# Extra PSUM banks for the attention score heads of the last group

A Trainium2 kernel in raw Bass, reviewed for correctness before it was run.

## The reference

~~~python
import numpy as np
import jax
import jax.numpy as jnp
def _softmax(x, axis=-1):
    return jax.nn.softmax(x, axis=axis)
def _gelu(x):
    return jax.nn.gelu(x, approximate=True)
def _silu(x):
    return jax.nn.silu(x)
def _sigmoid(x):
    return jax.nn.sigmoid(x)
def _layernorm(x, axis=-1, eps=1e-05):
    m = jnp.mean(x, axis=axis, keepdims=True)
    v = jnp.var(x, axis=axis, keepdims=True)
    return (x - m) / jnp.sqrt(v + eps)
def _scatter_add(tgt, idx, src, axis=0):
    return tgt.at[idx].add(src)
def _segment_sum(src, seg, n):
    return jax.ops.segment_sum(src, seg, n)
kernel_name = 'mk_macaron_d1_jaxref_r8_8198d4'
def setup_inputs(seed: int=0):
    np.random.seed(seed)
    _w = jnp.asarray
    def _L0_attn_setup():
        import jax, jax.numpy as jnp
        import numpy as np
        EMBED_DIM = 256
        NUM_HEADS = 32
        NUM_KV_HEADS = 8
        HEAD_DIM = EMBED_DIM // NUM_HEADS
        KV_REPEAT = NUM_HEADS // NUM_KV_HEADS
        ROPE_BASE = 10000.0
        def rotate_half(x):
            x_even = x[..., ::2]
            x_odd = x[..., 1::2]
            return jnp.stack((-x_odd, x_even), axis=-1).reshape(x.shape)
        def rope_cos_sin(seq_len, dtype, start_pos=0):
            inv_freq = 1.0 / ROPE_BASE ** (jnp.arange(0, HEAD_DIM, 2, dtype=jnp.float32) / HEAD_DIM)
            pos = jnp.arange(start_pos, start_pos + seq_len, dtype=jnp.float32)
            freqs = jnp.outer(pos, inv_freq)
            cos = jnp.repeat(jnp.cos(freqs), 2, axis=-1).astype(dtype)
            sin = jnp.repeat(jnp.sin(freqs), 2, axis=-1).astype(dtype)
            return (cos[None, None], sin[None, None])
        key = jax.random.key(seed)
        ks = jax.random.split(key, 5)
        s = 0.02
        x = jax.random.normal(ks[0], (2, 256, EMBED_DIM), dtype=jnp.float32)
        Wq = jax.random.normal(ks[1], (EMBED_DIM, EMBED_DIM), dtype=jnp.float32) * s
        Wk = jax.random.normal(ks[2], (EMBED_DIM, NUM_KV_HEADS * HEAD_DIM), dtype=jnp.float32) * s
        Wv = jax.random.normal(ks[3], (EMBED_DIM, NUM_KV_HEADS * HEAD_DIM), dtype=jnp.float32) * s
        Wo = jax.random.normal(ks[4], (EMBED_DIM, EMBED_DIM), dtype=jnp.float32) * s
        return {'x': x, 'Wq': Wq, 'bq': jnp.zeros((EMBED_DIM,), jnp.float32), 'Wk': Wk, 'bk': jnp.zeros((NUM_KV_HEADS * HEAD_DIM,), jnp.float32), 'Wv': Wv, 'bv': jnp.zeros((NUM_KV_HEADS * HEAD_DIM,), jnp.float32), 'Wo': Wo, 'bo': jnp.zeros((EMBED_DIM,), jnp.float32)}
    _L0_attn_in = _L0_attn_setup()
    def _L0_ffn_setup():
        import jax, jax.numpy as jnp
        import numpy as np
        def _sparsify_2to4(h):
            B, S, I = h.shape
            g = h.reshape(B, S, I // 4, 4)
            a = jnp.abs(g)
            _, idx = jax.lax.top_k(a, 2)
            pos = jnp.arange(4)
            mask = (pos == idx[..., 0:1]) | (pos == idx[..., 1:2])
            return (g * mask.astype(g.dtype)).reshape(B, S, I)
        key = jax.random.key(seed)
        k1, k2, k3, k4 = jax.random.split(key, 4)
        B, S, H, I = (4, 256, 256, 1024)
        x = jax.random.normal(k1, (B, S, H), dtype=jnp.float32)
        w_gate = jax.random.normal(k2, (H, I), dtype=jnp.float32) / np.sqrt(H)
        w_up = jax.random.normal(k3, (H, I), dtype=jnp.float32) / np.sqrt(H)
        w_down = jax.random.normal(k4, (I, H), dtype=jnp.float32) / np.sqrt(I)
        return {'x': x, 'w_gate': w_gate, 'w_up': w_up, 'w_down': w_down}
    _L0_ffn_in = _L0_ffn_setup()
    _d = {'L0_attn_x': _L0_attn_in['x'], 'L0_attn_Wq': _L0_attn_in['Wq'], 'L0_attn_bq': _L0_attn_in['bq'], 'L0_attn_Wk': _L0_attn_in['Wk'], 'L0_attn_bk': _L0_attn_in['bk'], 'L0_attn_Wv': _L0_attn_in['Wv'], 'L0_attn_bv': _L0_attn_in['bv'], 'L0_attn_Wo': _L0_attn_in['Wo'], 'L0_attn_bo': _L0_attn_in['bo'], 'L0_ffn_w_gate': _L0_ffn_in['w_gate'], 'L0_ffn_w_up': _L0_ffn_in['w_up'], 'L0_ffn_w_down': _L0_ffn_in['w_down']}
    _x0 = _d['L0_attn_x']
    _d['L0_attn_x'] = jax.random.normal(jax.random.fold_in(jax.random.key(seed), 1), (2, 1024, 256), dtype=_x0.dtype)
    del _x0
    return _d
def reference(L0_attn_x, L0_attn_Wq, L0_attn_bq, L0_attn_Wk, L0_attn_bk, L0_attn_Wv, L0_attn_bv, L0_attn_Wo, L0_attn_bo, L0_ffn_w_gate, L0_ffn_w_up, L0_ffn_w_down):
    def _L0_attn_ref(x, Wq, bq, Wk, bk, Wv, bv, Wo, bo):
        import jax, jax.numpy as jnp
        import numpy as np
        EMBED_DIM = 256
        NUM_HEADS = 32
        NUM_KV_HEADS = 8
        HEAD_DIM = EMBED_DIM // NUM_HEADS
        KV_REPEAT = NUM_HEADS // NUM_KV_HEADS
        ROPE_BASE = 10000.0
        def rotate_half(x):
            x_even = x[..., ::2]
            x_odd = x[..., 1::2]
            return jnp.stack((-x_odd, x_even), axis=-1).reshape(x.shape)
        def rope_cos_sin(seq_len, dtype, start_pos=0):
            inv_freq = 1.0 / ROPE_BASE ** (jnp.arange(0, HEAD_DIM, 2, dtype=jnp.float32) / HEAD_DIM)
            pos = jnp.arange(start_pos, start_pos + seq_len, dtype=jnp.float32)
            freqs = jnp.outer(pos, inv_freq)
            cos = jnp.repeat(jnp.cos(freqs), 2, axis=-1).astype(dtype)
            sin = jnp.repeat(jnp.sin(freqs), 2, axis=-1).astype(dtype)
            return (cos[None, None], sin[None, None])
        B, T, C = x.shape
        q = (x @ Wq + bq).reshape(B, T, NUM_HEADS, HEAD_DIM).transpose(0, 2, 1, 3)
        k = (x @ Wk + bk).reshape(B, T, NUM_KV_HEADS, HEAD_DIM).transpose(0, 2, 1, 3)
        v = (x @ Wv + bv).reshape(B, T, NUM_KV_HEADS, HEAD_DIM).transpose(0, 2, 1, 3)
        cos, sin = rope_cos_sin(T, q.dtype, start_pos=0)
        q = q * cos + rotate_half(q) * sin
        k = k * cos + rotate_half(k) * sin
        k_rep = jnp.repeat(k, KV_REPEAT, axis=1)
        v_rep = jnp.repeat(v, KV_REPEAT, axis=1)
        scale = np.sqrt(HEAD_DIM).astype(np.float32)
        scores = jnp.einsum('bhqd,bhkd->bhqk', q, k_rep) / scale
        qpos = jnp.arange(T)[:, None]
        kpos = jnp.arange(T)[None, :]
        scores = jnp.where((kpos > qpos)[None, None], -jnp.inf, scores)
        attn = jax.nn.softmax(scores, axis=-1)
        out = jnp.einsum('bhqk,bhkd->bhqd', attn, v_rep)
        out = out.transpose(0, 2, 1, 3).reshape(B, T, C)
        return out @ Wo + bo
    def _L0_ffn_ref(x, w_gate, w_up, w_down):
        import jax, jax.numpy as jnp
        import numpy as np
        def _sparsify_2to4(h):
            B, S, I = h.shape
            g = h.reshape(B, S, I // 4, 4)
            a = jnp.abs(g)
            _, idx = jax.lax.top_k(a, 2)
            pos = jnp.arange(4)
            mask = (pos == idx[..., 0:1]) | (pos == idx[..., 1:2])
            return (g * mask.astype(g.dtype)).reshape(B, S, I)
        h = jax.nn.silu(jnp.einsum('bsh,hi->bsi', x, w_gate)) * jnp.einsum('bsh,hi->bsi', x, w_up)
        h_sparse = _sparsify_2to4(h)
        return jnp.einsum('bsi,ih->bsh', h_sparse, w_down)
    x = L0_attn_x
    x = x + 0.5 * _L0_ffn_ref(_layernorm(x, axis=-1), L0_ffn_w_gate, L0_ffn_w_up, L0_ffn_w_down)
    x = x + _L0_attn_ref(_layernorm(x, axis=-1), L0_attn_Wq, L0_attn_bq, L0_attn_Wk, L0_attn_bk, L0_attn_Wv, L0_attn_bv, L0_attn_Wo, L0_attn_bo)
    x = x + 0.5 * _L0_ffn_ref(_layernorm(x, axis=-1), L0_ffn_w_gate, L0_ffn_w_up, L0_ffn_w_down)
    return x
_drawn_inputs = setup_inputs
def setup_inputs(seed=0):
    import zlib
    import numpy as np
    out = dict(_drawn_inputs(seed))
    spreads = {'L0_attn_bq': (0.0, 0.8),
     'L0_attn_bk': (0.0, 0.8),
     'L0_attn_bv': (0.0, 0.285),
     'L0_attn_bo': (0.0, 0.1)}
    factors = {'L0_attn_Wq': 8.0, 'L0_attn_Wk': 8.0, 'L0_attn_Wv': 5.52}
    for name, (base, spread) in spreads.items():
        noise = np.random.default_rng([zlib.crc32(name.encode()), seed]).standard_normal(out[name].shape)
        drawn = base * np.exp(spread * noise) if base else spread * noise
        out[name] = jnp.asarray(drawn.astype(out[name].dtype))
    for name, factor in factors.items():
        out[name] = (out[name] * factor).astype(out[name].dtype)
    return out
~~~

## The kernel before

This version passed the check below.

Parts that the change does not touch are left out, as marked.

~~~python
import concourse.bass as bass
from concourse import mybir
from collections import namedtuple
from contextlib import ExitStack
F32 = mybir.dt.float32
F32R = mybir.dt.float32r
BF16 = mybir.dt.bfloat16
ALU = mybir.AluOpType
ACT = mybir.ActivationFunctionType
P = 128
EPS = 1e-5
ROPE_BASE = 10000.0
MASKED = -1.0e30
LOWEST = -3.0e38
def wait_apart(engine, sem, value, passed):
    engine.wait_ge(sem, value)
    engine.sem_inc(passed, 1)
def make_identity(pool, ident, signal):
    pool.memset(ident[:], 0.0).then_inc(signal, 1)
    pool.wait_ge(signal, 1)
    pool.affine_select(out=ident[:], in_=ident[:], compare_op=ALU.not_equal, fill=1.0, base=0,
                       pattern=[[-1, P]], channel_multiplier=1).then_inc(signal, 1)
# ... lines 23 to 64 left out
def banks(nc, groups):
    with ExitStack() as listed:
        return [[listed.enter_context(nc.psum_tensor(name, shape, F32)) for name, shape in group] for group in groups]
class NormedChunks:
    def __init__(self, nc, ctx, tag, x, ident, N, keep_all=False, region=None, xt_ps=None):
# ... lines 70 to 74 left out
        TPC, C, KT = self.TPC, self.C, self.KT
        def sb(name, shape, dt):
            if region is not None:
                return region.take(f"{tag}_{name}", shape, dt)
            return ctx.enter_context(nc.sbuf_tensor(f"{tag}_{name}", shape, dt))
        def sem(name):
            return ctx.enter_context(nc.semaphore(f"{tag}_{name}"))
# ... lines 82 to 90 left out
        self.xt_ps = xt_ps if xt_ps is not None else ctx.enter_context(nc.psum_tensor(f"{tag}_xt_ps", [P, KT, N], F32))
# ... lines 92 to 158 left out
class WeightLoads:
    def __init__(self, nc, ctx, tag, loads):
        self.loads = loads
        self.loaded = [ctx.enter_context(nc.semaphore(f"{tag}_loaded{n}")) for n in range(len(loads))]
        self.hi_ready = ctx.enter_context(nc.semaphore(f"{tag}_w_hi_ready"))
        self.ready = ctx.enter_context(nc.semaphore(f"{tag}_w_ready"))
# ... lines 165 to 178 left out
def ffn_programs(nc, ctx, tag, x, weights, tiles, first_loads=None, out_rows=None, joined=None, follower=None):
    _, TILES, C = x.shape
    KT = C // P
    wg, wu, wd = weights
    BLKS = wd[0].shape[1]
    J = 4
    N = 512
    TPC = N // P
    CHUNKS = TILES // TPC
    SPARSIFY_STEPS = 10
    HALVES = 2
    TPH = TPC // HALVES
    LAST = (CHUNKS * BLKS - 1) * J
# ... lines 192 to 194 left out
    def sem(name):
        return ctx.enter_context(nc.semaphore(f"{tag}_{name}"))
# ... lines 197 to 228 left out
    def tensor(pe):
        def gate_up(c, blk, j, first):
# ... lines 231 to 242 left out
            else:
                for w, ps in zip((wg, wu), gu[i]):
                    for k in range(KT):
                        last = normed.products(pe, c, k, [[part[:, k, blk, j, :] for part in w]], [ps[:]],
                                               first_use=(blk == 0 and j == 0 and w is wg))
                    last.then_inc(gate_done if w is wg else up_done, 1)
        def down_tile(blk, j, t):
            rows = slice(t * P, (t + 1) * P)
# ... lines 251 to 270 left out
        def last_down():
            for half in range(HALVES):
                for j in range(J):
                    pe.wait_ge(hi_ready, LAST + half * J + j + 1)
                    pe.wait_ge(lo_ready, LAST + half * J + j + 1)
                    for t in range(half * TPH, (half + 1) * TPH):
                        down_tile(BLKS - 1, j, t)
# ... lines 278 to 315 left out
    def scalar(act):
# ... lines 317 to 321 left out
        def last_high_part(half, j):
            act.wait_ge(hs_ready, LAST + half * J + j + 1)
            cols = slice(half * TPH * P, (half + 1) * TPH * P)
            act.activation(hs_hi[:, BLKS - 1, j, cols], hs[:, j, cols], ACT.Copy).then_inc(hi_ready, 1)
# ... lines 326 to 360 left out
        if follower:
            act.wait_ge(w_loads.ready, len(w_loads.loads))
            follower.high_weights(act)
        for c in range(1, CHUNKS - 1):
# ... lines 365 to 372 left out
    def vector(dve):
# ... lines 374 to 408 left out
        def low_part(blk, j):
            dve.wait_ge(hi_ready, LAST - J + j + 1)
            dve.tensor_tensor(hs_lo[:, blk, j, :], hs[:, j, :], hs_hi[:, blk, j, :].bitcast(F32), ALU.subtract).then_inc(lo_ready, 1)
        def last_keep(half, j):
# ... lines 413 to 417 left out
        def last_low_part(half, j):
            dve.wait_ge(hi_ready, LAST + half * J + j + 1)
            cols = slice(half * TPH * P, (half + 1) * TPH * P)
            dve.tensor_tensor(hs_lo[:, BLKS - 1, j, cols], hs[:, j, cols], hs_hi[:, BLKS - 1, j, cols].bitcast(F32),
# ... lines 422 to 497 left out
    def gpsimd(pool):
# ... lines 499 to 506 left out
        if first_loads:
            make_identity(pool, normed.ident, x_loads.ident_ready)
            pool.wait_ge(x_loads.ident_ready, 2)
            pool.tensor_copy(x_loads.ident_bf[:], normed.ident[:]).then_inc(x_loads.ident_ready, 1)
        if not joined:
            normed.inverse_deviation(pool, 0)
# ... lines 513 to 520 left out
    def sync(sp):
# ... lines 522 to 535 left out
        if follower:
            sp.wait_ge(w_loads.ready, len(w_loads.loads))
    return Programs(tensor, scalar, vector, gpsimd, sync)
def qkv_programs(nc, ctx, x, normed, FIRST, w_raw, raw_loaded, bias_cols, bv_row, cos_t, sin_t, q_rows, k_rows, v, group_rows, region, qk_ps, hooks):
    N = 512
    B_T = x.shape[1] * P
    CHUNKS = B_T // N
    QM = 2
    UNITS = QM + 1
    _, KVH, _, HD = v.shape
    KV = KVH * HD
    def sb(name, shape, dt):
        return region.take(f"qkv_{name}", shape, dt)
    def sem(name):
        return ctx.enter_context(nc.semaphore(f"qkv_{name}"))
    TPC, KT = normed.TPC, normed.KT
# ... lines 552 to 554 left out
    T = group_rows.T
# ... lines 556 to 577 left out
    PARTS = 2
# ... lines 579 to 707 left out
    def sync(sp):
# ... lines 709 to 722 left out
        FIRST_BATCH = T // N
        for c in range(FIRST_BATCH):
            store(c)
        group_rows.wait_stored(sp, FIRST_BATCH)
        sp.wait_ge(group_rows.filled, 2)
        group_rows.load_m(sp, 0)
        for c in range(FIRST_BATCH, CHUNKS):
            store(c)
            if c == FIRST_BATCH:
                group_rows.copy_s(sp, 0)
                sp.wait_ge(group_rows.filled, 4)
                group_rows.load_m(sp, 1)
    def banks_free(pe, bank):
        if bank == "m":
            pe.wait_ge(v_ready, CHUNKS)
# ... lines 738 to 741 left out
class GroupRows:
    LOADS = 2
    LANE = 64
    def __init__(self, nc, ctx, region, q_rows, k_rows, T, HD):
        HEADS, KVH = q_rows.shape[0] // HD, k_rows.shape[0] // HD
# ... lines 747 to 756 left out
        self.filled = ctx.enter_context(nc.semaphore("rows_filled"))
        self.s_loaded = [ctx.enter_context(nc.semaphore(f"s_loaded{e}")) for e in range(2)]
        self.m_loaded = [ctx.enter_context(nc.semaphore(f"m_loaded{e}")) for e in range(2)]
        self.stored = [[ctx.enter_context(nc.semaphore(f"rows_stored{u}_{part}")) for part in range(2)] for u in range(3)]
# ... lines 761 to 780 left out
class Output:
    def __init__(self, nc, ctx, late, hole, x, wo_rows, inverse_rows, KVH, QPK, HD, T, N, y_banks):
        self.x, self.wo_rows, self.KVH, self.QPK, self.HD, self.T, self.N = x, wo_rows, KVH, QPK, HD, T, N
        _, TILES, C = x.shape
# ... lines 785 to 788 left out
        KT = self.KT
        assert QPK * 32 == P and KT == 2 and TILES * P == 2 * T
        tokens = TILES * P
        def sem(name):
            return ctx.enter_context(nc.semaphore(f"out_{name}"))
# ... lines 794 to 869 left out
    def split(self, pool, n):
        b, k, qc = self.EARLY[n]
        chunks = len([c for c in self.EARLY if c[0] == b])
        pool.wait_ge(self.spread_done[b], 16 * chunks)
        cols = self.columns(b, qc)
# ... lines 875 to 901 left out
    def project(self, pe, pair):
        b, qc = divmod(pair // 2, self.QC)
        if pair == 0:
            pe.wait_ge(self.wo_lo_ready, 1)
        pe.wait_ge(self.lo_ready, len(self.EARLY) if b else self.KT * (qc + 1))
        if b == 1:
            pe.wait_ge(self.last_lo_ready, qc + 1)
        if pair >= 2:
            pe.wait_ge(self.y_added, pair - 1)
        for half in range(2):
            rows = slice((2 * pair + half) * P, (2 * pair + half + 1) * P)
            n = 0
            for k in range(self.KT):
                for at, wo in ((self.at_hi, self.wo[0]), (self.at_hi, self.wo[1]), (self.at_lo, self.wo[0])):
                    last = pe.matmul(self.y_ps[pair % 2][:, half, :], at[:, k, rows], wo[:, k, :],
                                     start=(half == 0 and n == 0), stop=(n == 3 * self.KT - 1), skip_group_check=True)
                    n += 1
        last.then_inc(self.y_done, 1)
    def add(self, dve, pair, x_biased):
        dve.wait_ge(x_biased, 2 * pair + 2)
        dve.wait_ge(self.y_done, pair + 1)
        rows = self.x[:, 2 * pair:2 * pair + 2, :].rearrange("p t c -> p (t c)")
        dve.tensor_tensor(rows, self.y_ps[pair % 2][:].rearrange("p t c -> p (t c)"), rows, ALU.add).then_inc(self.y_added, 1)
def attention_programs(nc, ctx, group_rows, v, region, s_ps, m_ps, o_ps, output, normed, ident_bf, x, bo_row, T, HD, earlier):
    q, k, m_loaded = group_rows.q, group_rows.k, group_rows.m_loaded
    s_lane, m_lane = group_rows.s_lane, group_rows.m_lane
    ROWS = group_rows.ROWS
    SHIFT = 2
    KVH = v.shape[1]
    B = x.shape[1] * P // T
    GROUPS = B * KVH
    QPK = group_rows.QPK
    KB = T // P
    N = 512
    QC = T // N
    TPC = N // P
    SCALE = 1.0 / float(HD) ** 0.5
    assert QPK == 4 and QC == 2 and GROUPS % 2 == 0 and ROWS + SHIFT <= group_rows.LANE
    S_UNITS = []
    for qc in range(QC):
        full = [(kb, 0, N, 0) for kb in range(TPC * qc)]
        ends = [(TPC * qc + i, i * P, N - i * P, i * P) for i in range(TPC)]
        joined = (ends[3][0], ends[3][1], P, 0)
        S_UNITS += [(qc, [piece]) for piece in full + ends[:1]] + [(qc, [ends[2]]), (qc, [ends[1], joined])]
    SU = len(S_UNITS)
    SPAN = [slice(min(at for *_, at in pieces), N) for _, pieces in S_UNITS]
    MASKS = [[at for kb, _, _, at in pieces if kb >= TPC * qc] for qc, pieces in S_UNITS]
    DIAGONAL = [u for u in range(SU) if MASKS[u]]
    CHUNK_FIRST = [[q for q, _ in S_UNITS].index(qc) for qc in range(QC)]
    CHUNK_LAST = [first - 1 for first in CHUNK_FIRST[1:]] + [SU - 1]
    M_UNITS = [(t, h, kc, min(N, (t + 1) * P - kc * N)) for t in range(KB) for kc in range(t // TPC + 1)
               for h in range(QPK)]
    MU = len(M_UNITS)
    MU_HALF = TPC * QPK
    def fills(half):
# ... lines 957 to 960 left out
        shared = [three_one[0], twos[0], *three_one[1:3], twos[1], three_one[3]]
        narrow, count = len(shared), len(whole) + len(shared)
        for i in range(count):
            turn = i * narrow // count != (i + 1) * narrow // count
            yield (shared if turn else whole).pop(0)
    M_FILLS = [*fills(M_UNITS[:MU_HALF]), *fills(M_UNITS[MU_HALF:])]
    M_UNITS = [unit for fill in M_FILLS for unit in fill]
    FILL_AT = [i for i, fill in enumerate(M_FILLS) for _ in fill]
    FILL_FIRST = [FILL_AT.index(i) for i in range(len(M_FILLS))]
    FILL_LAST = [first + len(fill) - 1 for first, fill in zip(FILL_FIRST, M_FILLS)]
    COLUMNS = [slice(0, unit[3]) if unit is fill[0] else slice(N - unit[3], N) for fill in M_FILLS for unit in fill]
    assert len(M_UNITS) == MU and all(sum(unit[3] for unit in fill) == N for fill in M_FILLS)
    AHEAD = 2
    M_BANKS = 4
    S_BANKS = 3
    LAST = GROUPS - 1
    ORDER = ("smmmssvsmsmmsmvsmstmmsmssmvmsssmm"
             "mmsmvmsmsmsmvsmsmsmvsmsmmsvsmssms"
             "msmmmsmmsvssmmmsmvssmmmmtssmsmvsmm")
    FIRST_MAXIMA = 16
    FIRST_TURNS = (26, 11)
    LEAD_IN = 1
    FIRST_HEADS = (AHEAD + LEAD_IN) * QPK
    assert [ORDER.count(kind) for kind in "smtv"] == [SU * QPK, MU, QC, SU]
    def steps(g):
        count = dict.fromkeys("smtv", 0)
        for kind in ORDER:
# ... lines 988 to 995 left out
            elif kind == "t":
                n += (g + 1) * QC
                taken = n >= GROUPS * QC
            else:
                n += g * SU
                taken = n < LEAD_IN
            if not taken:
                yield kind, n
    first_steps = [*(("m", n) for n in range(FIRST_TURNS[0])), ("t", 0), *(("m", n) for n in range(FIRST_TURNS[0], MU + FIRST_TURNS[1])),
                   ("t", 1), *(("m", n) for n in range(MU + FIRST_TURNS[1], MU + FIRST_MAXIMA))]
    RING = [step for step in first_steps + [step for g in range(GROUPS) for step in steps(g) if step[0] in "mt"]
            if step[0] == "t" or step[1] % MU in FILL_FIRST]
    RING_BANK = {step: i % M_BANKS for i, step in enumerate(RING)}
    BANK_USER = dict(zip(RING[M_BANKS:], RING))
    def turn_bank(n):
        return RING_BANK["t", n]
    def unit_bank(n):
        return RING_BANK["m", n - n % MU + FILL_FIRST[FILL_AT[n % MU]]]
    def sb(name, shape, dt):
        return region.take(f"att_{name}", shape, dt)
    def sem(name):
        return ctx.enter_context(nc.semaphore(f"att_{name}"))
    vs = [sb(f"vs{e}", [P, KB, 32], F32) for e in range(2)]
    probs = [sb(f"probs{i}", [P, QPK, N], F32) for i in range(5)]
    causal = sb("causal", [P, N], F32)
    scratch = [sb(f"scratch{i}", [P, N], BF16) for i in range(M_BANKS)]
# ... lines 1022 to 1026 left out
    sums = [sb(f"sums{qc}", [P, N], F32) for qc in range(QC)]
    bo = sb("bo", [P, x.shape[2]], F32)
    t_ps = [ps[:QPK * SHIFT, :N // 2].bitcast(BF16) for ps in m_ps]
    masks_ready = sem("masks_ready")
    ones_ready = sem("ones_ready")
    s_loaded = group_rows.s_loaded
    shift_loaded = [sem(f"shift_loaded{i}") for i in range(QC)]
    bo_loaded = sem("bo_loaded")
    v_staged = sem("v_staged")
    m_done = sem("m_done")
    m_taken = sem("m_taken")
    top_ready = sem("top_ready")
    high_ready = sem("high_ready")
    shift_ready = sem("shift_ready")
    t_done = sem("t_done")
    shift_t_ready = sem("shift_t_ready")
    s_done = sem("s_done")
    exp_done = sem("exp_done")
    masked = sem("masked")
    pv_done = sem("pv_done")
    o_taken = sem("o_taken")
    passed = sem("passed")
    x_biased = sem("x_biased")
    banks_free, v_ready = earlier
    WEIGHTS_AT = 2
    FIRST_SCORES = M_BANKS
    assert FIRST_SCORES in FILL_FIRST
    S_FROM = 38
    STAGE_AT = LEAD_IN
    assert FIRST_HEADS <= (MU - S_FROM + 1) // 2 + FIRST_TURNS[1]
    PAIR_AFTER = {1: 0, 2: 1, 5: 2, 6: 3}
    TURN_AFTER = 7
    INVERT = {GROUPS // 2 + 2: 0, GROUPS // 2 + 6: 1}
    INVERT_AT = (6, 12, 18, 24)
    SPLIT = {GROUPS // 2 + 3: (0, 1), GROUPS // 2 + 4: (2, 3), GROUPS // 2 + 6: (4, 5)}
    def wait_bank(pe, step):
        if step in BANK_USER:
            kind, n = BANK_USER[step]
            if kind == "m":
                pe.wait_ge(m_taken, n - n % MU + FILL_LAST[FILL_AT[n % MU]] + 1)
            else:
                pe.wait_ge(shift_t_ready, n + 1)
    def maximum_scores(pe, n):
        g, m = divmod(n, MU)
        t, h, kc, cols = M_UNITS[m]
        if m == 0:
            pe.wait_ge(m_loaded[g % 2], 16 * 2 * (g // 2 + 1))
        wait_bank(pe, ("m", n))
        pe.matmul(m_ps[unit_bank(n)][:, COLUMNS[m]], q[g % 2][m_lane, h, t * P:(t + 1) * P],
                      k[g % 2][m_lane, kc * N:kc * N + cols],
                  start=True, stop=True).then_inc(m_done, 1)
    def turn_shift(pe, n):
        pe.wait_ge(shift_ready, n + 1)
        wait_bank(pe, ("t", n))
        for t in range(TPC):
            last = pe.transpose(t_ps[turn_bank(n)][:, t * P:(t + 1) * P],
                                shift[n % QC][:, t, :, :].rearrange("p h s -> p (h s)"), ident_bf[:])
        last.then_inc(t_done, 1)
    def first_scores(pe):
        banks_free(pe, "m")
        for n in range(FIRST_SCORES):
            maximum_scores(pe, n)
    def tensor(pe):
        def s_head(n):
            g, u, h = n // (SU * QPK), n // QPK % SU, n % QPK
            qc, pieces = S_UNITS[u]
            if h == 0 and u == 0:
                pe.wait_ge(s_loaded[g % 2], 16 * 2 * (g // 2 + 1))
            if h == 0 and u in CHUNK_FIRST:
                pe.wait_ge(shift_loaded[qc], 16 * QPK * (g + 2 if g == LAST else g + 1))
            if n >= S_BANKS:
                pe.wait_ge(exp_done, n - S_BANKS + 1)
            lane = m_lane if g == LAST and h % 2 else s_lane
            for kb, q0, w, at in pieces:
                last = pe.matmul(s_ps[n % S_BANKS][:, at:at + w], k[g % 2][lane, kb * P:(kb + 1) * P],
                                 q[g % 2][lane, h, qc * N + q0:qc * N + q0 + w], start=True, stop=True)
            last.then_inc(s_done, 1)
        def value_unit(g, u):
            qc, pieces = S_UNITS[u]
            n = g * SU + u
            if u == 0:
                pe.wait_ge(v_staged, g + 1)
            if u in CHUNK_FIRST:
                pe.wait_ge(o_taken, QC * g + qc)
            pe.wait_ge(exp_done, QPK * (n + 1))
            if u in DIAGONAL:
                pe.wait_ge(masked, g * sum(map(len, MASKS)) + sum(map(len, MASKS[:u + 1])))
            for kb, q0, w, at in pieces:
                for h in range(QPK):
                    last = pe.matmul(o_ps[32 * h:32 * (h + 1), q0:q0 + w], vs[g % 2][:, kb, :],
                                     probs[u % len(probs)][:, h, at:at + w],
                                     start=(u in CHUNK_FIRST), stop=(u in CHUNK_LAST), skip_group_check=True)
            last.then_inc(pv_done, 1)
        def group(g):
            for kind, n in steps(g):
                if kind == "s":
                    s_head(n)
                elif kind == "m":
                    maximum_scores(pe, n)
                elif kind == "t":
                    turn_shift(pe, n)
                else:
                    u = n % SU
                    value_unit(g, u)
                    if g == LAST and u in PAIR_AFTER:
                        if PAIR_AFTER[u] == 0:
                            pe.wait_ge(m_taken, GROUPS * MU)
                            pe.wait_ge(shift_t_ready, GROUPS * QC)
                        output.project(pe, PAIR_AFTER[u])
                    if g == LAST and u == TURN_AFTER:
                        normed.transpose(pe, 0)
        pe.sem_inc(pv_done, len(probs))
        heads = 0
        for kind, n in first_steps[FIRST_SCORES:]:
# ... lines 1141 to 1143 left out
            maximum_scores(pe, n)
            if n >= MU or (n >= S_FROM and (n - S_FROM) % 2 == 0):
                if heads == 0:
                    banks_free(pe, "s")
# ... lines 1148 to 1150 left out
        for u in range(LEAD_IN):
            value_unit(0, u)
        for g in range(GROUPS):
            group(g)
    def m_unit(dve, g, m):
        t, h, kc, n = M_UNITS[m]
        bank, at = unit_bank(g * MU + m), COLUMNS[m]
        top_of = maxima[:, h, t, kc:kc + 1]
        if m in FILL_FIRST:
            wait_apart(dve, m_done, g * MU + FILL_LAST[FILL_AT[m]] + 1, passed)
        if kc == t // TPC:
            dve.tensor_tensor_reduce(out=scratch[bank][:, at], in0=m_ps[bank][:, at], in1=causal[:, N - n:], scale=1.0,
                                     scalar=LOWEST, op0=ALU.add, op1=ALU.max, accum_out=top_of).then_inc(m_taken, 1)
        else:
            dve.tensor_reduce(top_of, m_ps[bank][:, at], mybir.AxisListType.X, ALU.max).then_inc(m_taken, 1)
    def first_maxima(dve):
        dve.memset(maxima[:], LOWEST).then_inc(passed, 1)
# ... lines 1168 to 1171 left out
    def vector(dve):
        def join_maxima(g):
            dve.wait_ge(m_taken, (g + 1) * MU)
            dve.wait_ge(shift_ready, QC * g)
            dve.tensor_reduce(top[:], maxima[:, :, TPC:, :].rearrange("p h t k -> p t h k"), mybir.AxisListType.X, ALU.max)\
                .then_inc(top_ready, 1)
        def group(g):
            for m in range(MU):
                if g and m == 0:
                    dve.wait_ge(shift_ready, QC * (g - 1) + 1)
# ... lines 1182 to 1185 left out
            join_maxima(g)
        for g in range(GROUPS):
            group(g)
        output.add(dve, 0, x_biased)
        output.add(dve, 1, x_biased)
        tiles_ready(dve, 0)
        normed.statistics(dve, 0)
        normed.normalise(dve, 0)
        for piece in range(output.PIECES):
            output.last_invert(dve, 0, piece)
        output.add(dve, 2, x_biased)
        output.last_split(dve, 0)
        output.add(dve, 3, x_biased)
        normed.both_parts(dve, 0)
    def scalar(act):
        def exponentials(n):
            u, h = n // QPK % SU, n % QPK
            if h == 0:
                act.wait_ge(pv_done, n // QPK + 1)
            act.wait_ge(s_done, n + 1)
            act.activation(probs[u % len(probs)][:, h, SPAN[u]], s_ps[n % S_BANKS][:, SPAN[u]], ACT.Exp,
                           scale=SCALE).then_inc(exp_done, 1)
        def take_shift(n):
            act.wait_ge(t_done, n + 1)
            act.wait_ge(shift_loaded[n % QC], 16 * QPK * (n // QC))
            act.activation(shift_t[n % QC], t_ps[turn_bank(n)], ACT.Copy).then_inc(shift_t_ready, 1)
        def take_sums(g, qc):
            act.wait_ge(pv_done, g * SU + CHUNK_LAST[qc] + 1 + len(probs))
            if g:
                output.wait_stored(act, g - 1, qc)
            act.activation(sums[qc][:], o_ps[:], ACT.Copy).then_inc(o_taken, 1)
        take_shift(0)
        for n in range(FIRST_HEADS):
            exponentials(n)
        take_shift(1)
        ended = []
        for g in range(GROUPS):
            for kind, n in steps(g):
                if kind == "s":
                    exponentials(n)
                    if ended:
                        take_sums(*ended.pop())
                elif kind == "t":
                    take_shift(n)
                elif kind == "v" and n % SU in CHUNK_LAST:
                    ended.append((g, CHUNK_LAST.index(n % SU)))
        take_sums(*ended.pop())
        act.wait_ge(o_taken, QC * GROUPS)
        output.store(act, sums, LAST, QC - 1, numerators=False)
    def gpsimd(pool):
        def mask(g, u):
            wait_apart(pool, exp_done, QPK * (g * SU + u + 1), passed)
            for at in MASKS[u]:
                blk = probs[u % len(probs)][:, :, at:at + P]
                pool.affine_select(out=blk, in_=blk, compare_op=ALU.is_ge, fill=0.0, base=0,
                                   pattern=[[0, QPK], [1, P]], channel_multiplier=-1).then_inc(masked, 1)
# ... lines 1242 to 1246 left out
        def add_bias(g):
            tile = x[:, g:g + 1, :].rearrange("p a c -> p (a c)")
            pool.tensor_tensor(tile, tile, bo[:], ALU.add).then_inc(x_biased, 1)
        def split_maxima(g, qc):
            if qc:
                pool.wait_ge(top_ready, g + 1)
                whole = top[:]
            else:
                pool.wait_ge(m_taken, g * MU + MU_HALF)
                whole = maxima[:, :, :TPC, 0].rearrange("p h t -> p t h")
            pool.tensor_copy(shift[qc][:, :, :, 0], whole).then_inc(high_ready, 1)
# ... lines 1258 to 1260 left out
        def mask_behind(n):
            g, u = n // (SU * QPK), n // QPK % SU
            if n % QPK == QPK - 1 and u in DIAGONAL:
                mask(g, u)
                if u == CHUNK_LAST[0]:
                    add_bias(g)
                    if g == WEIGHTS_AT + 1:
                        output.split_weights(pool)
                    for chunk in SPLIT.get(g, ()):
                        output.split(pool, chunk)
                    if g == LAST:
                        normed.inverse_deviation(pool, 0)
        def group(g):
            for kind, n in steps(g):
# ... lines 1275 to 1280 left out
                elif kind == "v" and n % SU == STAGE_AT and g < LAST:
                    pool.wait_ge(pv_done, g * SU + len(probs))
                    stage_values(g + 1)
        for e in range(2):
# ... lines 1285 to 1303 left out
    def sync(sp):
        LOADS = group_rows.LOADS
        load_m = group_rows.load_m
        def load_shift(g, qc):
            sp.wait_ge(shift_t_ready, QC * g + qc + 1)
            for lane in (s_lane, m_lane) if g == LAST else (s_lane,):
                rows = slice(lane.start + ROWS, lane.start + ROWS + SHIFT)
# ... lines 1311 to 1316 left out
        def next_m(g):
            sp.wait_ge(s_loaded[g % 2], 16 * LOADS * (g // 2 + 1))
            sp.wait_ge(m_done, MU * (g + 1))
            if g + 2 == KVH:
                group_rows.wait_stored(sp, GROUPS // KVH * QC)
            load_m(sp, g + 2)
        def group(g):
            if g < LAST:
                sp.wait_ge(s_done, QPK * SU * g)
                group_rows.copy_s(sp, g + 1)
                load_shift(g + 1, 0)
# ... lines 1328 to 1338 left out
            store_sums(g, 1)
        sp.dma_start(bo[:], bo_row.partition_broadcast(P)).then_inc(bo_loaded, 16)
        load_shift(0, 0)
        load_shift(0, 1)
# ... lines 1343 to 1345 left out
    def take_bank(pe):
        pe.wait_ge(o_taken, GROUPS * QC)
    def y_free(pe):
        pe.wait_ge(output.y_added, len(PAIR_AFTER) * B)
    def project(pe, blk, j):
        pair = {(0, 0): 4, (0, 1): 5, (1, 1): 6, (1, 3): 7}.get((blk, j))
        if pair is not None:
            output.project(pe, pair)
# ... lines 1354 to 1371 left out
def build(nc, x_in, w_qkv, bias_cols, bv, w_o, bo, w_gate, w_up, w_down, cos_t, sin_t, out, HD=8, SPLIT=4):
    B, T, C = x_in.shape
    TILES = B * T // P
    HID = w_gate.shape[1]
    KT, BLKS, J = C // P, HID // 512, 4
    FIRST = 512 // P
    KV = bv.shape[0]
    KVH = KV // HD
    with ExitStack() as ctx:
        def sb(name, shape, dt, on=ctx):
            return on.enter_context(nc.sbuf_tensor(name, shape, dt))
        x = sb("x", [P, TILES, C], F32)
        ident = sb("ident", [P, P], F32)
        ident_bf = sb("ident_bf", [P, P], BF16)
        parts = ("hi", "lo")
        wg = [sb(f"wg_{n}", [P, KT, BLKS, J, P], F32R) for n in parts]
# ... lines 1388 to 1391 left out
        q_rows = nc.dram_tensor("q_rows", [C, SPLIT, B * T], F32).ap()
        k_rows = nc.dram_tensor("k_rows", [KV, SPLIT, B * T], F32).ap()
        inverse_rows = nc.dram_tensor("inverse_rows", [3 * P // 4, HD, FIRST * P], F32).ap()
        N = FIRST * P
        bottom = next_free(nc)
        low = Region(nc, bottom)
        qkv_raw = low.take("qkv_raw", [P, KT, w_qkv.shape[1]], F32)
        v_at = low.at
        v = low.take("v", [P, KVH, TILES, HD], F32)
        group_rows = GroupRows(nc, ctx, low, q_rows, k_rows, T, HD)
        above = low.at
        end = nc.sbuf_usable_end // 32 * 32
        late_at = end - 4 * (2 * KT * TILES * P + 2 * KT * C)
        (xt1,), (gate10, up10, gate11, up11), (y1,) = banks(nc, [
            [("ffn1_xt_ps", [P, KT, N])], [(f"ffn1_{w}{i}", [P, N]) for i in range(2) for w in ("gate", "up")],
            [("ffn1_y_ps", [P, FIRST, C])]])
        _, qk = banks(nc, [[("qkv_unused", [P, KT, N])],
                           [(f"qkv_{w}{u}", [P, N]) for u in range(3) for w in ("plain", "swapped")]])
        qk_ps = [qk[2 * u:2 * u + 2] for u in range(3)]
        m_ps, s_ps, (o_ps,) = banks(nc, [[(f"att_m_ps{i}", [P, N]) for i in range(4)], [(f"att_s_ps{i}", [P, N]) for i in range(3)],
                                         [("att_o_ps", [P, N])]])
        _, out_ps = banks(nc, [[("out_unused", [P, KT, N])], [(f"out_y_ps{i}", [P, 2, C]) for i in range(2)]])
        (xt2,), (y2,), (gate20, up20, gate21, up21) = banks(nc, [
            [("ffn2_xt_ps", [P, KT, N])], [("ffn2_y_ps", [P, FIRST, C])],
            [(f"ffn2_{w}{i}", [P, N]) for i in range(2) for w in ("gate", "up")]])
        kept = Region(nc, v_at)
        raw = Region(nc, above)
        raw_g, raw_u = (raw.take(f"raw_{n}", [P, BLKS, KT, 512], F32) for n in ("g", "u"))
        raw_d = raw.take("raw_d", [P, BLKS, J, C], F32)
        usual = Region(nc, raw.at)
        normed1 = NormedChunks(nc, ctx, "ffn1", x, ident, N, xt_ps=xt1, region=usual)
        homes1 = Homes(usual, dict.fromkeys(("ffn1_silu", "ffn1_hs", "ffn1_hs_hi", "ffn1_hs_lo"), kept))
        loads = []
        for b in range(BLKS):
            for w, raw_w, (hi, lo) in ((w_gate, raw_g, wg), (w_up, raw_u, wu)):
                loads.append((w.rearrange("(k p) n -> p k n", p=P)[:, :, b * 512:(b + 1) * 512], raw_w[:, b],
                              raw_w[:, b].rearrange("p k (q j) -> p k j q", j=J), hi[:, :, b], lo[:, :, b]))
        for b in range(BLKS):
            loads.append((w_down.rearrange("(b p j) c -> p b j c", p=P, j=J)[:, b], raw_d[:, b], raw_d[:, b],
                          wd[0][:, b], wd[1][:, b]))
        qkv_raw_loaded = ctx.enter_context(nc.semaphore("qkv_raw_loaded"))
        x_loads = XLoads([(x[:, :FIRST], x_rows[:, :FIRST]), (x[:, FIRST:], x_rows[:, FIRST:])],
                         ctx.enter_context(nc.semaphore("ident_ready")), ident_bf,
# ... lines 1435 to 1438 left out
        between = {"fills": []}
        qkv, follower, earlier = qkv_programs(nc, ctx, x, normed1, TILES // FIRST, qkv_raw[:], qkv_raw_loaded, bias_cols, bv, cos_t, sin_t,
                                              q_rows, k_rows, v, group_rows, qkv_homes, qk_ps, between)
        assert weights_home.at <= raw.at and turned_home.at <= end
        ffn1 = ffn_programs(nc, ctx, "ffn1", x, (wg, wu, wd), Tiles(normed1, homes1, [[gate10, up10], [gate11, up11]], y1),
                            first_loads=(x_loads, WeightLoads(nc, ctx, "ffn1", loads)), follower=follower)
        assert kept.at <= above and usual.at <= end
        hole = Region(nc, bottom)
        m_hole, s_hole = (Region(nc, group_rows.at[e]) for e in range(2))
        normed2 = NormedChunks(nc, ctx, "ffn2", x, ident, N, xt_ps=xt2,
                               region=Homes(hole, {"ffn2_xn": m_hole, "ffn2_xt_hi": m_hole, "ffn2_xt_lo": m_hole}))
        late_hole = Region(nc, hole.at)
        att_region = Region(nc, above)
        late = Region(nc, late_at)
        output = Output(nc, ctx, late, hole, x, w_o.rearrange("(k p) n -> p k n", p=P), inverse_rows, KVH, C // HD // KVH, HD, T, N, out_ps)
        attention, before_groups, first_scores, first_maxima, hooks = attention_programs(
            nc, ctx, group_rows, v, att_region, s_ps, m_ps, o_ps, output, normed2, ident_bf, x, bo, T, HD, earlier)
        between["fills"] += [lambda pool: group_rows.fill_q(pool, 0),
                    lambda pool: (group_rows.fill_k(pool, 0), before_groups(pool)),
                    lambda pool: (group_rows.fill_q(pool, 1), group_rows.fill_k(pool, 1))]
        between["first_scores"], between["first_maxima"] = first_scores, first_maxima
        assert att_region.at <= late_at
        homes2 = Homes(s_hole, {**dict.fromkeys(("ffn2_silu", "ffn2_rank", "ffn2_both_low", "ffn2_tilt"), late_hole), "ffn2_hs": m_hole})
        ffn2 = ffn_programs(nc, ctx, "ffn2", x, (wg, wu, wd), Tiles(normed2, homes2, [[gate20, up20], [gate21, up21]], y2),
                            out_rows=out_rows, joined=Joined(*hooks))
        assert late_hole.at <= group_rows.at[0] and m_hole.at <= group_rows.at[1] and s_hole.at <= late_at
        run(nc, ctx, ffn1, qkv, attention, ffn2)
def rope_tables(T, HD):
    import numpy as np
    inverse = (1.0 / np.float32(ROPE_BASE) ** (np.arange(0, HD, 2, dtype=np.float32) / np.float32(HD))).astype(np.float32)
    angles = np.outer(np.arange(T, dtype=np.float32), inverse).astype(np.float32)
    cos = np.repeat(np.cos(angles), 2, axis=1).T
    sin = np.repeat(np.sin(angles), 2, axis=1).T * np.tile(np.array([[-1.0], [1.0]], np.float32), (HD // 2, 1))
    return (np.ascontiguousarray(np.tile(cos, (P // HD, 1)), dtype=np.float32),
            np.ascontiguousarray(np.tile(sin, (P // HD, 1)), dtype=np.float32))
def swapped(a):
    return a.reshape(*a.shape[:-1], -1, 2)[..., ::-1].reshape(a.shape)
def kernel(**inputs):
# ... lines 1477 to 1481 left out
    B, T, C = x.shape
    HD = 8
# ... lines 1484 to 1488 left out
    cos_t, sin_t = rope_tables(T, HD)
    arrays = {"x": x, "w_qkv": w_qkv, "bias_cols": bias_cols, "bv": a["attn_bv"], "w_o": a["attn_Wo"], "bo": a["attn_bo"],
              "w_gate": a["ffn_w_gate"], "w_up": a["ffn_w_up"], "w_down": a["ffn_w_down"], "cos_t": cos_t, "sin_t": sin_t}
    nc = bacc.Bacc("TRN2", target_bir_lowering=False, num_devices=1)
    arrays = {f"in_{name}": np.ascontiguousarray(value) for name, value in arrays.items()}
    args = [nc.dram_tensor(name, value.shape, mybir.dt.from_np(value.dtype), kind="ExternalInput").ap()
            for name, value in arrays.items()]
    out = nc.dram_tensor("out", x.shape, F32, kind="ExternalOutput").ap()
# ... lines 1497 to 1500 left out
~~~

## The change

The score heads of attention rotate over three PSUM banks, which ties the tensor engine closely to the exponentials on the scalar engine. In the last group no row maxima or shift turns are left, so two of the four maxima banks stand idle until the second feed-forward block transposes into them. The change lends those two banks to the score heads of units 2 to 7 of the last group, so that five heads can be in flight. A table built beforehand gives each head the least recently used bank and the earlier head whose exponential must be finished first.

~~~diff
--- before.py
+++ after.py
@@ -921,9 +921,9 @@
         dve.wait_ge(x_biased, 2 * pair + 2)
         dve.wait_ge(self.y_done, pair + 1)
         rows = self.x[:, 2 * pair:2 * pair + 2, :].rearrange("p t c -> p (t c)")
         dve.tensor_tensor(rows, self.y_ps[pair % 2][:].rearrange("p t c -> p (t c)"), rows, ALU.add).then_inc(self.y_added, 1)
-def attention_programs(nc, ctx, group_rows, v, region, s_ps, m_ps, o_ps, output, normed, ident_bf, x, bo_row, T, HD, earlier):
+def attention_programs(nc, ctx, group_rows, v, region, s_ps, m_ps, m_spare, o_ps, output, normed, ident_bf, x, bo_row, T, HD, earlier):
     q, k, m_loaded = group_rows.q, group_rows.k, group_rows.m_loaded
     s_lane, m_lane = group_rows.s_lane, group_rows.m_lane
     ROWS = group_rows.ROWS
     SHIFT = 2
@@ -1058,8 +1058,17 @@
     TURN_AFTER = 7
     INVERT = {GROUPS // 2 + 2: 0, GROUPS // 2 + 6: 1}
     INVERT_AT = (6, 12, 18, 24)
     SPLIT = {GROUPS // 2 + 3: (0, 1), GROUPS // 2 + 4: (2, 3), GROUPS // 2 + 6: (4, 5)}
+    FIVE_HEADS = range((LAST * SU + AHEAD) * QPK, (LAST * SU + TURN_AFTER + 1) * QPK)
+    s_all = [*s_ps, *m_spare]
+    S_BANK, S_USER = [], []
+    last_user = {bank: bank - S_BANKS if bank < S_BANKS else -2 * S_BANKS + bank for bank in range(len(s_all))}
+    for n in range(GROUPS * SU * QPK):
+        bank = min(range(len(s_all) if n in FIVE_HEADS else S_BANKS), key=last_user.get)
+        S_BANK.append(bank)
+        S_USER.append(last_user[bank])
+        last_user[bank] = n
     def wait_bank(pe, step):
         if step in BANK_USER:
             kind, n = BANK_USER[step]
             if kind == "m":
@@ -1093,13 +1102,16 @@
             if h == 0 and u == 0:
                 pe.wait_ge(s_loaded[g % 2], 16 * 2 * (g // 2 + 1))
             if h == 0 and u in CHUNK_FIRST:
                 pe.wait_ge(shift_loaded[qc], 16 * QPK * (g + 2 if g == LAST else g + 1))
-            if n >= S_BANKS:
-                pe.wait_ge(exp_done, n - S_BANKS + 1)
+            if S_USER[n] >= 0:
+                pe.wait_ge(exp_done, S_USER[n] + 1)
+            elif S_BANK[n] >= S_BANKS:
+                pe.wait_ge(m_taken, GROUPS * MU)
+                pe.wait_ge(shift_t_ready, GROUPS * QC)
             lane = m_lane if g == LAST and h % 2 else s_lane
             for kb, q0, w, at in pieces:
-                last = pe.matmul(s_ps[n % S_BANKS][:, at:at + w], k[g % 2][lane, kb * P:(kb + 1) * P],
+                last = pe.matmul(s_all[S_BANK[n]][:, at:at + w], k[g % 2][lane, kb * P:(kb + 1) * P],
                                  q[g % 2][lane, h, qc * N + q0:qc * N + q0 + w], start=True, stop=True)
             last.then_inc(s_done, 1)
         def value_unit(g, u):
             qc, pieces = S_UNITS[u]
@@ -1202,9 +1214,9 @@
             u, h = n // QPK % SU, n % QPK
             if h == 0:
                 act.wait_ge(pv_done, n // QPK + 1)
             act.wait_ge(s_done, n + 1)
-            act.activation(probs[u % len(probs)][:, h, SPAN[u]], s_ps[n % S_BANKS][:, SPAN[u]], ACT.Exp,
+            act.activation(probs[u % len(probs)][:, h, SPAN[u]], s_all[S_BANK[n]][:, SPAN[u]], ACT.Exp,
                            scale=SCALE).then_inc(exp_done, 1)
         def take_shift(n):
             act.wait_ge(t_done, n + 1)
             act.wait_ge(shift_loaded[n % QC], 16 * QPK * (n // QC))
@@ -1409,8 +1421,9 @@
                            [(f"qkv_{w}{u}", [P, N]) for u in range(3) for w in ("plain", "swapped")]])
         qk_ps = [qk[2 * u:2 * u + 2] for u in range(3)]
         m_ps, s_ps, (o_ps,) = banks(nc, [[(f"att_m_ps{i}", [P, N]) for i in range(4)], [(f"att_s_ps{i}", [P, N]) for i in range(3)],
                                          [("att_o_ps", [P, N])]])
+        m_spare = m_ps[:2]
         _, out_ps = banks(nc, [[("out_unused", [P, KT, N])], [(f"out_y_ps{i}", [P, 2, C]) for i in range(2)]])
         (xt2,), (y2,), (gate20, up20, gate21, up21) = banks(nc, [
             [("ffn2_xt_ps", [P, KT, N])], [("ffn2_y_ps", [P, FIRST, C])],
             [(f"ffn2_{w}{i}", [P, N]) for i in range(2) for w in ("gate", "up")]])
@@ -1451,9 +1464,9 @@
         att_region = Region(nc, above)
         late = Region(nc, late_at)
         output = Output(nc, ctx, late, hole, x, w_o.rearrange("(k p) n -> p k n", p=P), inverse_rows, KVH, C // HD // KVH, HD, T, N, out_ps)
         attention, before_groups, first_scores, first_maxima, hooks = attention_programs(
-            nc, ctx, group_rows, v, att_region, s_ps, m_ps, o_ps, output, normed2, ident_bf, x, bo, T, HD, earlier)
+            nc, ctx, group_rows, v, att_region, s_ps, m_ps, m_spare, o_ps, output, normed2, ident_bf, x, bo, T, HD, earlier)
         between["fills"] += [lambda pool: group_rows.fill_q(pool, 0),
                     lambda pool: (group_rows.fill_k(pool, 0), before_groups(pool)),
                     lambda pool: (group_rows.fill_q(pool, 1), group_rows.fill_k(pool, 1))]
         between["first_scores"], between["first_maxima"] = first_scores, first_maxima
~~~

## The check

The check is the build for the chip, then a run in the instruction-level simulator with its race detector on. The run must end, and the outputs must be finite and agree with the reference within bounds. The ways it can end:

A. it passes
B. a data race: two accesses to the same memory (SBUF, PSUM or DRAM) that nothing orders, a PSUM bank conflict among them
C. a semaphore race: a wait that different increments can meet, or an increment or clear that is not ordered with a wait and can change what the wait sees
D. deadlock or hang: instructions wait on each other for ever, whether the build finds the cycle, the simulator stops, or the run times out
E. NaN or inf turns up in an output or on the way
F. wrong values: finite, but they differ from the reference by more than the check allows
G. a read of memory that was never written or still holds another tile's data, or an access out of bounds
H. the build refuses the kernel: no space, an operand or instruction that the hardware rules do not allow, or a check of the builder such as low-precision accumulation
I. the chip stops the program with an error

## The review, before the run

Sizes used throughout: `GROUPS` = 16, `LAST` = 15, `SU` = 10, `QPK` = 4, `MU` = 48, `QC` = 2. There are 640 heads, and `FIVE_HEADS` is 608 to 631.

**Which banks are lent.** Each `banks` call closes its stack, so every list starts again at bank 0.
- `m_ps` is banks 0–3, `s_ps` 4–6 and `o_ps` 7.
- `out_unused` spans 0–1, so `out_ps` is 2–3. `ffn2_xt_ps` is 0–1, `y2` is 2–3 and the gate/up banks are 4–7.
- `m_spare = m_ps[:2]` is therefore banks 0–1. It misses the projection banks that `output.project` fills after units 1, 2, 5 and 6. The next user is `normed.transpose(pe, 0)`.

**Taking the banks over.** Earlier readers are the vector engine (maxima) and the scalar engine (`take_shift` from `t_ps`).
- Heads 608 and 609 find `S_USER` of -3 and -2 on banks 3 and 4 of `s_all`. Both wait for `m_taken` at 768 and `shift_t_ready` at 32, the final totals.
- No "m" or "t" step remains in the last group. The visible "t" branch drops n >= 32. The first "t" of `ORDER` follows only 8 "m", while its shift needs 16 maxima, so the "m" steps must run ahead by `FIRST_MAXIMA`.

**Deadlock at the earlier wait.** This wait used to come only before projection pair 0; it now comes at head 608.
- With the maxima 16 ahead, group 14 has only 32 of them, all before its second "t".
- Head 608 is the first head of group 15 if scores run `AHEAD` units ahead. Even with a lead of 12 heads it would directly follow that second "t".
- `take_shift(31)` stands at the same "t" in the scalar stream and waits only for `t_done` 32, from earlier tensor work, and for the shift loads of groups 0 to 14. Shift 31 already needs `top_ready` 16, hence all 768 maxima. No cycle forms.

**Handing the banks back.** `normed.transpose(pe, 0)` follows `value_unit(15, 7)`, which waits `exp_done` at 4 × 158 = 632. Heads 0 to 631 have then been read, and 631 is the last head that may hold a spare bank. Heads 632–639 choose only among `s_ps`. This boundary deserves the least trust; it is exact, with no head to spare.

**The rotation.**
- Up to 607 the table gives n % 3 with user n-3, as before.
- Then 608→3, 609→4, 610→2 (user 605), 611→0 (606), 612→1 (607), 613→3 (608), with period five.
- On leaving: 632→1 (627), 633→2 (630), 634→0 (631), 635→1 (632).
- The wait `S_USER[n] + 1` is right because one engine raises `exp_done` in head order. Heads 0–2 have negative users on banks below 3 and wait for nothing, as before.
- `exponentials` reads the same `s_all[S_BANK[n]]` after `s_done` n+1.

**Orders lost through weaker waits.** Value units still wait for their own `exp_done` and `masked`. The feed-forward gate banks are reused after value unit 159, which waits for all 640 exponentials. `sums`, `probs` and the row buffers keep their own semaphores.

**Collisions inside the tensor engine.** In the last group, odd heads use another lane than even heads. The Trainium skill's page "PSUM — Partial Sum Buffer" says writes from different row tiles into one bank can collide. Consecutive heads always have different banks, including at 607/608 and 631/632.

**Uninitialised reads and flags.** `SPAN` covers exactly the columns written by the unit's pieces. Each product has `start=True`, so old has_written bits in the lent banks do not matter.

**Semaphores.** No semaphore or increment is added. Each counter awaited in the changed lines has one incrementing engine.

**Build and Python.** `TURN_AFTER`, `LAST` and `AHEAD` are defined before the table. All five banks are fp32 [P, N]. The signature and the call agree in order. No new memory is allocated.

**Numerics.** The same products and exponentials run with the same operands.

What remains is code not shown: a hidden user of banks 0–1 during units 2 to 7, or one that assumes n % 3. Nothing visible suggests either.

A 91%, B 4%, C 1%, D 2%, E 0.3%, F 1%, G 0.3%, H 0.3%, I 0.1%.
Forecast: A

## The result

The version passed the check. It also gave the right result on a Trainium2 chip.

## An earlier try

An earlier version of this change failed with a data race:

~~~text
PsumBankConflict: PSUM bank conflict (core 0): PE WRITE(ffn2_xt_ps) and the earlier Activation READ(att_m_ps1) both use PSUM bank 1, partitions 0-31, and nothing orders them: the earlier instruction is Activation instruction #833 and engine PE is only synchronized with Activation instructions through #832. Two engines may not access one 2048-byte PSUM bank within the same 32-partition quadrant at the same time, reads included and whether or not their bytes overlap (here partitions 0-127 on Activation and 0-127 on PE): the bank is one single-ported RAM per partition and the hardware does not arbitrate. On trn2 the NEFF runs to completion and NRT reports TRAINIUM_NC_ERROR_TYPE_PSUM_COLLISION (NRT_EXEC_COMPLETED_WITH_ERR, code 1004), a colliding read can return corrupted data and a colliding Activation or DVE write is mostly dropped; measured for every pairing of a PE write, an Activation read or write and a DVE read or write in one block, clean across quadrants and across banks. Order the two with a semaphore wait, or put them on different banks. (neuron-cc's scheduler fences such pairs, in a pass concourse does not run; Tile serializes the accesses to each PSUM bank.)
[cut]
~~~

From that version to this one:

~~~diff
--- before.py
+++ after.py
@@ -1053,22 +1053,27 @@
     assert FIRST_SCORES in FILL_FIRST
     S_FROM = 38
     STAGE_AT = LEAD_IN
     assert FIRST_HEADS <= (MU - S_FROM + 1) // 2 + FIRST_TURNS[1]
     PAIR_AFTER = {1: 0, 2: 1, 5: 2, 6: 3}
     TURN_AFTER = 7
     INVERT = {GROUPS // 2 + 2: 0, GROUPS // 2 + 6: 1}
     INVERT_AT = (6, 12, 18, 24)
     SPLIT = {GROUPS // 2 + 3: (0, 1), GROUPS // 2 + 4: (2, 3), GROUPS // 2 + 6: (4, 5)}
-    FIVE_FROM = (LAST * SU + AHEAD) * QPK
-    FIVE = [*m_spare, *(s_ps[(FIVE_FROM + i) % S_BANKS] for i in range(S_BANKS))]
-    def s_bank(n):
-        return s_ps[n % S_BANKS] if n < FIVE_FROM else FIVE[(n - FIVE_FROM) % len(FIVE)]
+    FIVE_HEADS = range((LAST * SU + AHEAD) * QPK, (LAST * SU + TURN_AFTER + 1) * QPK)
+    s_all = [*s_ps, *m_spare]
+    S_BANK, S_USER = [], []
+    last_user = {bank: bank - S_BANKS if bank < S_BANKS else -2 * S_BANKS + bank for bank in range(len(s_all))}
+    for n in range(GROUPS * SU * QPK):
+        bank = min(range(len(s_all) if n in FIVE_HEADS else S_BANKS), key=last_user.get)
+        S_BANK.append(bank)
+        S_USER.append(last_user[bank])
+        last_user[bank] = n
     def wait_bank(pe, step):
         if step in BANK_USER:
             kind, n = BANK_USER[step]
             if kind == "m":
                 pe.wait_ge(m_taken, n - n % MU + FILL_LAST[FILL_AT[n % MU]] + 1)
             else:
                 pe.wait_ge(shift_t_ready, n + 1)
     def maximum_scores(pe, n):
         g, m = divmod(n, MU)
@@ -1092,28 +1097,26 @@
             maximum_scores(pe, n)
     def tensor(pe):
         def s_head(n):
             g, u, h = n // (SU * QPK), n // QPK % SU, n % QPK
             qc, pieces = S_UNITS[u]
             if h == 0 and u == 0:
                 pe.wait_ge(s_loaded[g % 2], 16 * 2 * (g // 2 + 1))
             if h == 0 and u in CHUNK_FIRST:
                 pe.wait_ge(shift_loaded[qc], 16 * QPK * (g + 2 if g == LAST else g + 1))
-            if n == FIVE_FROM:
+            if S_USER[n] >= 0:
+                pe.wait_ge(exp_done, S_USER[n] + 1)
+            elif S_BANK[n] >= S_BANKS:
                 pe.wait_ge(m_taken, GROUPS * MU)
                 pe.wait_ge(shift_t_ready, GROUPS * QC)
-            elif n > FIVE_FROM + 1:
-                pe.wait_ge(exp_done, n - len(FIVE) + 1)
-            elif S_BANKS <= n < FIVE_FROM:
-                pe.wait_ge(exp_done, n - S_BANKS + 1)
             lane = m_lane if g == LAST and h % 2 else s_lane
             for kb, q0, w, at in pieces:
-                last = pe.matmul(s_bank(n)[:, at:at + w], k[g % 2][lane, kb * P:(kb + 1) * P],
+                last = pe.matmul(s_all[S_BANK[n]][:, at:at + w], k[g % 2][lane, kb * P:(kb + 1) * P],
                                  q[g % 2][lane, h, qc * N + q0:qc * N + q0 + w], start=True, stop=True)
             last.then_inc(s_done, 1)
         def value_unit(g, u):
             qc, pieces = S_UNITS[u]
             n = g * SU + u
             if u == 0:
                 pe.wait_ge(v_staged, g + 1)
             if u in CHUNK_FIRST:
                 pe.wait_ge(o_taken, QC * g + qc)
@@ -1206,19 +1209,19 @@
         output.last_split(dve, 0)
         output.add(dve, 3, x_biased)
         normed.both_parts(dve, 0)
     def scalar(act):
         def exponentials(n):
             u, h = n // QPK % SU, n % QPK
             if h == 0:
                 act.wait_ge(pv_done, n // QPK + 1)
             act.wait_ge(s_done, n + 1)
-            act.activation(probs[u % len(probs)][:, h, SPAN[u]], s_bank(n)[:, SPAN[u]], ACT.Exp,
+            act.activation(probs[u % len(probs)][:, h, SPAN[u]], s_all[S_BANK[n]][:, SPAN[u]], ACT.Exp,
                            scale=SCALE).then_inc(exp_done, 1)
         def take_shift(n):
             act.wait_ge(t_done, n + 1)
             act.wait_ge(shift_loaded[n % QC], 16 * QPK * (n // QC))
             act.activation(shift_t[n % QC], t_ps[turn_bank(n)], ACT.Copy).then_inc(shift_t_ready, 1)
         def take_sums(g, qc):
             act.wait_ge(pv_done, g * SU + CHUNK_LAST[qc] + 1 + len(probs))
             if g:
                 output.wait_stored(act, g - 1, qc)
~~~

## Which parts matter

Each of these was run through the same check:

- the change without its part at lines 1097 to 1101 (from `if n >= S_BANKS:`) of the kernel before: failed with a data race ("PsumBankConflict: PSUM bank conflict (core 0): PE WRITE(att_s_ps2) and the earlier Activation READ(att_s_ps2) both use PSUM bank 6, partitions 0-31, and nothing orders them: the earlier instruction is Activation instruction #808 and engine PE is only synchronized with Activation instructions through #806. Two engines may not access one 2048-byte PSUM bank within the same 32-partition quadrant at the same time, reads included and whether or not their bytes overlap (here partitions 0-127 on Activation and 0-127 on PE): the bank is one single-ported RAM per")

## Why

The riskiest place is the return of banks 0 and 1 to `normed.transpose(pe, 0)`. The earlier try failed there, and the counts show how.

`ORDER` places 31 "s" steps before the eighth "v". Taking the first "s" of the last group as head 608, where `FIVE_HEADS` begins, the tensor engine has issued heads 608 to 638 before value unit 7 and the transpose behind it. The code that fixes this numbering is left out, but the instruction numbers below agree with it.

In the earlier try all heads from 608 rotated over five banks, so 633 and 638 used `m_ps[0]`, and 634 and 639 used `m_ps[1]`. Value unit 7 waits for only 632 exponentials. Head 638's own wait, `n - len(FIVE) + 1`, gives 634, which covers head 633 but not 634. The transpose then wrote bank 1 while head 634's exponential could still be reading it.

The tool names Activation #833, with PE synchronized through #832. The run with a part left out gives the scale. There, head 611 goes to `s_ps[611 % 3]`, bank 2 of the score banks, after a wait that covers head 608. The scalar engine reads head 610 from `S_BANK[610]`, also 2. The message says #808 against #806, so head 608 is #806. `take_sums` for the first chunk of the last group adds one instruction after head 619, so head 634 is #806 + 26 + 1 = #833.

In the passing version, `range(len(s_all) if n in FIVE_HEADS else S_BANKS)` keeps heads 632 to 639 on the score banks. The last users of the lent banks are 628 and 629. `pe.wait_ge(exp_done, QPK * (n + 1))` in value unit 7 asks for 632, so both have been read. A range that ran on to the end would give heads 633, 634, 638 and 639 the lent banks again, as in the failed try.

The second place is the change of rotation. Heads 632 to 635 take score banks last used by 627, 630, 631 and 632, so their distances are 5, 3, 3 and 3. `pe.wait_ge(exp_done, S_USER[n] + 1)` follows each true user. A fixed distance of five would leave head 633 waiting only through 628 while its bank belongs to 630 (not run).

The third place is agreement of writer and reader. Both now index `s_all[S_BANK[n]]`. The run with the part left out kept `s_ps[n % S_BANKS]` and its old wait on the writing side, and it raced at the first head where the two disagreed about a bank still in use.

The fourth is entry. Heads 608 and 609 have negative users on banks 3 and 4 of `s_all`, so they wait for `m_taken` at 768 and `shift_t_ready` at 32. In code order the scalar engine's `take_shift(31)` stands in group 14, before the exponential of head 608. The tensor engine's `turn_shift` for it also stands before head 608. By the review's chain that shift needs `top_ready` 16, hence all 768 maxima. The waiter therefore needs nothing that lies behind it, and the run ended.

No run leaves out the two entry waits alone, so what each of them is needed for is read from the code. Whether the lent banks save time is not shown.

## On a chip

The kernel also gave the right result on a Trainium2 chip. The PSUM page of the Trainium skill says the hardware does not arbitrate bank collisions and that writes from different row tiles into one bank × quadrant can collide; here two score heads that follow each other on one bank, although on alternate lanes in the last group, are separated by the `exp_done` wait in the code. How the simulator treats two such PE writes is not shown.

## The review in hindsight

The forecast was right. The deciding step was handing the banks back: the review matched the 632 exponentials awaited by value unit 7 against the end of `FIVE_HEADS`, and that is exactly where the earlier try raced. The written-out table around 608 and 632, with each head's previous user, settled the second danger.

One claim there is wrong. The boundary is called "exact, with no head to spare", but the review's own period of five puts the last lent-bank users at 628 and 629, while 630 and 631 sit on score banks. Admitting head 632 to the range would still choose score bank 1. The review also did not count how far the tensor engine runs ahead. `ORDER` has 31 score steps before the eighth value step, so heads through 638 are issued before the transpose, and those from 632 on are not covered by value unit 7's wait for 632 exponentials.

## What to carry to other kernels

When PSUM banks are lent to a loop that issues work ahead of its consumer, count which trips have already been issued when the next owner writes the banks, and check that its wait covers the last borrower of each bank. When a rotation changes length, the distance to a bank's previous user may not be constant at the ends; derive the wait from the actual previous user. Let writer and reader use one bank table: the run that changed only the reader's side raced.
